# A change to a kernel

A Trainium2 kernel in raw Bass. Each change is traced through the code before it is run; then its result is given, and at the end why.

## The inputs

The reference program's inputs, by name, type and shape:

~~~text
L0_attn_x: float32 [8, 512, 128]
L0_attn_Wq: float32 [128, 128]
L0_attn_bq: float32 [128]
L0_attn_Wk: float32 [128, 128]
L0_attn_bk: float32 [128]
L0_attn_Wv: float32 [128, 128]
L0_attn_bv: float32 [128]
L0_attn_Wl: float32 [128, 128]
L0_attn_bl: float32 [128]
L0_attn_Wo: float32 [128, 128]
L0_attn_bo: float32 [128]
L0_ffn_w_router: float32 [128, 8]
L0_ffn_w1: float32 [8, 128, 512]
L0_ffn_b1: float32 [8, 512]
L0_ffn_w2: float32 [8, 512, 128]
L0_ffn_b2: float32 [8, 128]
L1_attn_W_in: float32 [128, 512]
L1_attn_W_conv: float32 [256, 1, 3]
L1_attn_W_xproj: float32 [256, 96]
L1_attn_W_dt: float32 [64, 256]
L1_attn_b_dt: float32 [256]
L1_attn_W_out: float32 [256, 128]
L1_attn_ln_g: float32 [256]
L1_attn_ln_b: float32 [256]
L1_ffn_router_w: float32 [128, 16]
L1_ffn_gate_w: float32 [16, 128, 64]
L1_ffn_up_w: float32 [16, 128, 64]
L1_ffn_down_w: float32 [16, 64, 128]
L1_ffn_shared_gate_w: float32 [128, 128]
L1_ffn_shared_up_w: float32 [128, 128]
L1_ffn_shared_down_w: float32 [128, 128]
~~~

## The kernel

This version passes the check below. Parts that the changes do not touch are left out, as marked.

~~~python
from contextlib import ExitStack
import concourse.bass as bass
from concourse import mybir
ALU = mybir.AluOpType
ACT = mybir.ActivationFunctionType
F32 = mybir.dt.float32
F32R = mybir.dt.float32r
BF16 = mybir.dt.bfloat16
AX_X = mybir.AxisListType.X
P = 128
B, T, E = 8, 512, 128
TILES = T // P
# ... lines 13 to 16 left out
H, HD = 16, 8
HG = 4
DI, DS, DTR = 256, 16, 64
DC = DI // P
# ... lines 21 to 24 left out
V_BDT, V_G, V_B = 44, 46, 48
NVEC = 50
N_ROWS, N_WEIGHTS = 9, 19
PHASES = ("moe0", "attn", "moe0", "moe1", "ssm", "moe1")
class Chain:
    def __init__(self, eng, sem, per):
        self.eng, self.sem, self.per, self.k, self.base = eng, sem, per, 0, 0
    def begin(self, n):
        self.base, self.k = n * self.per, 0
    def __call__(self, ins):
        self.k += 1
        ins.then_inc(self.sem, 1)
        self.eng.wait_ge(self.sem, self.base + self.k)
    def end(self):
        assert self.k == self.per, (self.k, self.per)
def build(nc, a, out, phases=PHASES):
    nc.disable_value_cache = True
    with ExitStack() as ctx:
# ... lines 43 to 46 left out
        bank = [ctx.enter_context(nc.psum_tensor(f"bank{i}", [P, 512], F32)) for i in range(8)]
# ... lines 48 to 60 left out
        vecs = sb("vecs", [P, NVEC])
# ... lines 62 to 91 left out
        def view(rows, cols, dt=F32, until=None):
            mem["count"] += 1
            return (until or mem[mem["now"]]).enter_context(nc.sbuf_tensor(f"shared{mem['count']}", [rows, cols], dt))[:, :]
# ... lines 95 to 106 left out
        def need(eng, semaphore, value):
            if not isinstance(value, int) or value > 0:
                eng.wait_ge(semaphore, value)
        def prior(b):
            return b - 1 if isinstance(b, int) else (b * (B - 3) + 1) // (B - 2)
        def flat(v):
            return v.rearrange("p a b -> p (a b)")
        def rsqrt(var_sem, k, done):
            nc.gpsimd.nop(nofuse=True)
            nc.gpsimd.tensor_scalar(var[:], mv[:, :, 1], EPS, None, ALU.add).then_inc(var_sem, 1)
            nc.gpsimd.wait_ge(var_sem, k + 1)
            nc.gpsimd.tensor_tensor(rs_y[:], var[:], neg_half[:], ALU.pow).then_inc(done, 1)
        def norm_a(v, f, b):
            chain = Chain(v, ln_chain, LN_STEPS)
# ... lines 121 to 130 left out
            nc.vector.nop(nofuse=True)
# ... lines 132 to 138 left out
        def norm_c(v, f, b):
# ... lines 140 to 142 left out
            for i in range(TILES):
                last = nc.vector.tensor_scalar(xn[:, i, :], x[:, i, :], mv[:, i, 0:1], rs_y[:, i:i + 1], ALU.subtract, ALU.mult)
# ... lines 145 to 151 left out
        def norm_act(f, par):
            nc.scalar.wait_ge(xnT_ps, f + 1)
            nc.scalar.copy(xnT[par][:], bank[7][:]).then_inc(xnT_ready, 1)
        def after_phases(eng, n):
            if n:
                eng.wait_ge(x_upd, B * n)
        def sequences(eng, body, c0=0):
            body(c0, 0, True, False)
            with eng.Fori(0, (B - 2) // 2) as i:
# ... lines 161 to 165 left out
        def load_weights(q):
# ... lines 167 to 181 left out
            for dst, src in weights:
                q.dma_start(dst, src).then_inc(w_loaded, 16)
            assert len(weights) == N_WEIGHTS
        moe_sems = {}
        def moe_phase(n, kind):
# ... lines 187 to 193 left out
            if kind not in moe_sems:
                moe_sems[kind] = {k: sem(f"moe{kind}_{k}") for k in names}
# ... lines 196 to 202 left out
            tmp = [view(P, T) for _ in range(2)]
            acc = [view(P, T) for _ in range(2)]
            xh, xl = ([view(P, T, F32R) for _ in range(2)] for _ in range(2))
            if kind == 0:
                RING = 2 * HC
                with ExitStack() as gone:
                    hid = [view(P, T, F32, gone) for _ in range(RING)]
                hl = [view(P, T, F32R) for _ in range(RING)]
                hh = [view(P, T, F32R) for _ in range(RING)]
                wh, wl_ = (view(P, NE0 * 2 * HID, F32R).rearrange("p (e k h) -> p e k h", e=NE0, k=2) for _ in range(2))
            else:
                hid = [view(P, T) for _ in range(5)]
                silu = [view(P, T) for _ in range(2)]
                gh, gl = (view(P, 2 * IT * P, F32R).rearrange("p (k j m) -> p k j m", k=2, j=IT) for _ in range(2))
# ... lines 217 to 237 left out
            def coef_act(b):
                nc.scalar.wait_ge(s["ct_ps"], b + 1)
                need(nc.scalar, s["row_loaded"], 16 * ROW_DMAS * b)
                nc.scalar.copy(coefT[0:ne, :], bank[6][0:ne, :]).then_inc(s["ct_sb"], 1)
            z, q, r, sel, th = (m[:, :, 0:ne] for m in (lg, rt_a, rt_b, rt_c, rt_th))
            def router_a(v, b):
                chain = Chain(v, s["rt_chain"], RT_STEPS)
# ... lines 245 to 249 left out
                nc.vector.tensor_tensor(z, ps, wide(rt_m), ALU.subtract).then_inc(s["z_ready"], 1)
# ... lines 251 to 255 left out
            def router_b(chain):
                chain(nc.vector.scalar_tensor_tensor(out=r, in0=sel, scalar=-BIG, in1=z, op0=ALU.mult, op1=ALU.add))
# ... lines 258 to 262 left out
                chain(nc.vector.tensor_tensor(sel, q, sel, ALU.add))
            def router_c(v, b, chain):
                v.wait_ge(s["th_ready"], b + 1)
                chain(nc.vector.tensor_scalar(r, th, -1.0, 1.0, ALU.mult, ALU.add))
                chain(nc.vector.reciprocal(r, r))
                chain(nc.vector.scalar_tensor_tensor(out=r, in0=th, scalar=1.0, in1=r, op0=ALU.add, op1=ALU.mult))
                chain(nc.vector.tensor_reduce(rt_n[:], r, AX_X, ALU.add))
# ... lines 270 to 284 left out
            def pool1(b, par, first_, last_):
# ... lines 286 to 288 left out
                for e in range(PAIRS):
                    need(nc.gpsimd, s["hid_ready"], PAIRS * (b - 1) + e + 1)
                    nc.gpsimd.nop(nofuse=True)
                    nc.gpsimd.partition_broadcast(coefB[:, e, :], row[0:1, 8 + e, :]).then_inc(s["bc_half"], 1)
                    nc.gpsimd.wait_ge(s["bc_half"], PAIRS * b + e + 1)
                    nc.gpsimd.nop(nofuse=True)
# ... lines 295 to 304 left out
            def back_dve(v, b):
                v.wait_ge(s["back_ready"], b + 1)
                nc.vector.tensor_tensor(flat(x_of(b % B)), bank[6][:], flat(x_of(b % B)), ALU.add).then_inc(x_upd, 1)
# ... lines 308 to 312 left out
            def xh_act(b, par):
                nc.scalar.wait_ge(xnT_ready, f0 + b + 1)
                nc.scalar.copy(xh[par][:], xnT[par][:]).then_inc(s["xh_ready"], 1)
            def xl_dve(v, b, par):
                v.wait_ge(s["xh_ready"], b + 1)
                nc.vector.tensor_tensor(xl[par][:], xnT[par][:], xh[par][:], ALU.subtract).then_inc(s["xl_ready"], 1)
# ... lines 319 to 325 left out
            def w_hi_act(e):
                nc.scalar.wait_ge(w_staged[e % 2], 32 * (occ * NE0 // 2 + e // 2 + 1))
                nc.scalar.copy(wh[:, e, :, :], staged[e % 2][:]).then_inc(s["w_hi"], 1)
            def w_lo_dve(v, e):
                v.wait_ge(s["w_hi"], NE0 * occ + e + 1)
                nc.vector.tensor_tensor(wl_[:, e, :, :], staged[e % 2][:], wh[:, e, :, :], ALU.subtract).then_inc(s["w_lo"], 1)
# ... lines 332 to 348 left out
            def gelu0(b, k):
# ... lines 350 to 352 left out
                nc.scalar.activation(hid[k % RING][:], bank[k % 4][:], ACT.Gelu_apprx_tanh,
                                     bias=vecs[:, V_B1 + k:V_B1 + k + 1]).then_inc(s["act_done"], 1)
            def hh_act(b, k):
                e, c = k // HC, k % HC
                nc.scalar.wait_ge(s["act_done"], CH * b + k + 1)
                nc.scalar.copy(hh[k % RING][:], hid[k % RING][:]).then_inc(s["hh_ready"], 1)
            def hl_dve(v, b, k):
# ... lines 360 to 366 left out
                nc.vector.tensor_tensor(hl[k % RING][:], hid[k % RING][:], hh[k % RING][:], ALU.subtract).then_inc(s["hl_ready"], 1)
            def combine0(v, b, par, e):
# ... lines 369 to 373 left out
                nc.vector.scalar_tensor_tensor(out=into[:], in0=bank[4 + e % 2][:], scalar=vecs[:, V_B2 + e:V_B2 + e + 1],
                                               in1=coefB[:, e, :], op0=ALU.add, op1=ALU.mult).then_inc(s["y_used"], 1)
            def mix_pool(b, par, e):
# ... lines 377 to 379 left out
                nc.gpsimd.tensor_tensor(acc[par][:], tmp[e % 2][:], acc[par][:], ALU.add).then_inc(s["mixed"], 1)
# ... lines 381 to 434 left out
            def pool0(b, par, first_, last_):
                nc.gpsimd.wait_ge(s["row_loaded"], 16 * (b + 1))
                for e in range(NE0):
                    need(nc.gpsimd, s["y_used"], NE0 * (b - 1) + e + 1)
                    nc.gpsimd.nop(nofuse=True)
# ... lines 440 to 455 left out
            def g_hi_act():
                for k, (j0, j1) in enumerate(SPLITS):
                    nc.scalar.copy(gh[:, :, j0:j1, :], gate_up[:, :, j0:j1, :]).then_inc(s["w_hi"], 1)
            def g_lo_dve(v, k):
                j0, j1 = SPLITS[k]
                v.wait_ge(s["w_hi"], 2 * occ + k + 1)
                nc.vector.tensor_tensor(gl[:, :, j0:j1, :], gate_up[:, :, j0:j1, :], gh[:, :, j0:j1, :],
                                        ALU.subtract).then_inc(s["w_lo"], 1)
# ... lines 464 to 472 left out
            def down1(b, par, j):
                if j == 0:
                    nc.tensor.wait_ge(s["gated"], IT * b + 1)
                    need(nc.tensor, s["acc_ready"], b - 1 if c0 else prior(b))
# ... lines 477 to 577 left out
                else:
                    c.wait_ge(w_loaded, 16 * N_WEIGHTS)
                    g_hi_act()
                router_act(c0)
                coef_act(c0)
                sequences(c, act0 if kind == 0 else act1, c0)
            def vector(v):
                after_phases(v, n)
                xl_dve(v, c0, 0)
                if kind == 0:
                    w_lo_dve(v, 0)
                    w_lo_dve(v, 1)
                else:
                    g_lo_dve(v, 0)
                    g_lo_dve(v, 1)
                router_dve(v, c0)
                sequences(v, lambda b, par, f, l: (dve0 if kind == 0 else dve1)(v, b, par, f, l), c0)
                if kind == 0:
                    combine0(v, c0 + B - 1, 1, NE0 - 2)
                    combine0(v, c0 + B - 1, 1, NE0 - 1)
                else:
                    weigh1(v, c0 + B - 1, 1, IT - 1)
                    sum1(v, c0 + B - 1, 1)
                back_dve(v, c0 + B - 1)
            def gpsimd(g):
                after_phases(g, n)
                sequences(g, pool0 if kind == 0 else pool1, c0)
                if kind == 0:
                    mix_pool(c0 + B - 1, 1, NE0 - 2)
                    mix_pool(c0 + B - 1, 1, NE0 - 1)
            def sync(q):
                if kind == 0:
                    load0(0)
                    load0(1)
                    if n == 0:
                        load_x_rest(q)
                after_phases(q, n)
                sequences(q, sync0 if kind == 0 else row_sp, c0)
            return {"tensor": tensor, "scalar": scalar, "vector": vector, "gpsimd": gpsimd, "sync": sync}
# ... lines 617 to 623 stand in the diff
            saved = {c: sem(f"p{n}_{c}_saved") for c in "qk"}
            ld = [[sem(f"p{n}_qk_loaded{i}{g}") for g in range(H // HG)] for i in range(2)]
            m_ld = [[sem(f"p{n}_m_loaded{i}{g}") for g in range(H // HG)] for i in range(2)]
            new_phase()
            qa = [view(P, H * T, BF16).rearrange("p (h t) -> p h t", h=H) for _ in range(2)]
            ka = [view(P, H * T, BF16).rearrange("p (h t) -> p h t", h=H) for _ in range(2)]
            v_all = view(P, B * TILES * H * (HD + 1)).rearrange("p (n h d) -> p n h d", h=H, d=HD + 1)
            v9 = [view(P, TILES * H * (HD + 1)).rearrange("p (n h d) -> p n h d", h=H, d=HD + 1) for _ in range(2)]
            new_part()
            q_sb, kk_sb, vv_sb, k_sb = (view(P, T) for _ in range(4))
            rest = {"q": view(P, T), "k": view(P, T)}
            parts = {c: [view(P, 3 * T, BF16).rearrange("p (j t) -> p j t", j=3) for _ in range(2)] for c in "qk"}
            new_part()
            probs = [view(P, HG * T).rearrange("p (h t) -> p h t", h=HG) for _ in range(2)]
            o_sb = view(P, T)
            o_tok = view(P, T).rearrange("p (i e) -> p i e", i=TILES)
            ot_sb = view(P, T)
            xbo = view(P, T)
            mneg = view(P, TILES * H).rearrange("p (i h) -> p i h", i=TILES)
            mrest = view(P, TILES * HG).rearrange("p (i h) -> p i h", i=TILES)
            mparts = view(P, TILES * 3 * HG, BF16).rearrange("p (i j h) -> p i j h", i=TILES, j=3)
            rec = view(P, TILES * HG).rearrange("p (i h) -> p i h", i=TILES)
            mT = [[view(3 * HG, T, BF16) for _ in range(H // HG)] for _ in range(2)]
            zero3, ones3 = view(3, T, BF16), view(3, T, BF16)
            scratch = {c: nc.dram_tensor(f"p{n}_{c}_parts", (B, 3, P, T), BF16, kind="Internal").ap() for c in "qk"}
            scale = float(HD) ** -0.5
            STEPS = (H // HG) * TILES
            def pe_a(b, par, first_, last_):
                x = xnT[par][:]
                nc.tensor.wait_ge(xnT_ready, f0 + b + 1)
                for i, (w, ps, sb_) in enumerate(((wq_p[:], "q_ps", "q_sb"), (wk[:], "kk_ps", "kk_sb"), (wv[:], "vv_ps", "vv_sb"))):
                    need(nc.tensor, s[sb_], b)
                    nc.tensor.matmul(bank[i][:], w, x, start=True, stop=True).then_inc(s[ps], 1)
                nc.tensor.wait_ge(s["kk_sb"], b + 1)
                need(nc.tensor, s["k_sb"], b)
                nc.tensor.matmul(bank[3][:], wl_p[:], kk_sb[:], start=True, stop=True).then_inc(s["k_ps"], 1)
                nc.tensor.wait_ge(s["vv_sb"], b + 1)
                need(nc.tensor, s["v_sb"], b)
                for i in range(TILES):
                    last = nc.tensor.matmul(bank[4][:, i * P:(i + 1) * P], vv_sb[:, i * P:(i + 1) * P], wl[:], start=True, stop=True)
                last.then_inc(s["v_ps"], 1)
                if not last_:
                    norm_pe(f0 + b + 1)
            def act_a(b, par, first_, last_):
                def biased(i, ps, dst, at, done, free, count):
                    nc.scalar.wait_ge(s[ps], b + 1)
                    need(nc.scalar, s[free], count)
                    nc.scalar.activation(dst[:], bank[i][:], ACT.Identity, bias=vecs[:, at:at + 1]).then_inc(s[done], 1)
                biased(1, "kk_ps", kk_sb, V_BK, "kk_sb", "k_ps", b)
# ... lines 673 to 693 stand in the diff
                    norm_c(v, f0 + b + 1, b + 1)
                v.wait_ge(s["v_ps"], b + 1)
                nc.vector.tensor_tensor(
                    v_all[:, bass.ds(b * TILES, TILES), :, 0:HD], bank[4][:].rearrange("p (i h d) -> p i h d", i=TILES, d=HD),
# ... lines 698 to 709 stand in the diff
                    nc.sync.dma_start(scratch[c][bass.ds(b, 1)].rearrange("o j p t -> p (o j) t"), parts[c][par][:]).then_inc(saved[c], 16)
            NLD = 7
            M0, M1 = 6 * HD, 6 * HD + 3
            GB = H // HG
            def load(b, par, g):
                q, k = (scratch[c][bass.ds(b, 1)].rearrange("o j (d h) t -> (o j d) h t", h=H)[:, g * HG:(g + 1) * HG, :] for c in "qk")
                hs = slice(g * HG, (g + 1) * HG)
                for r, j, w in ((0, 0, 3), (3, 1, 2), (5, 2, 1)):
                    src = q[j * HD:(j + 1) * HD].unsqueeze(0).to_broadcast([w, HD, HG, T])
                    nc.sync.dma_start(qa[par][r * HD:(r + w) * HD, hs, :], src).then_inc(ld[par][g], 16)
                for r, j, w in ((0, 0, 3), (3, 0, 2), (5, 0, 1)):
                    nc.sync.dma_start(ka[par][r * HD:(r + w) * HD, hs, :], k[j * HD:(j + w) * HD]).then_inc(ld[par][g], 16)
                nc.sync.dma_start(qa[par][M0:M1, hs, :], zero3.unsqueeze(1).to_broadcast([3, HG, T])).then_inc(ld[par][g], 16)
            def max_pe(b, par, t):
                h, i = t // TILES, t % TILES
                if t % (HG * TILES) == 0:
                    nc.tensor.wait_ge(ld[par][h // HG], 16 * NLD * (b // 2 + 1))
                need(nc.tensor, s["mx_read"], H * TILES * b + t - 1)
                nc.tensor.matmul(bank[t % 2][:], qa[par][:, h, i * P:(i + 1) * P], ka[par][:, h, :], start=True, stop=True).then_inc(s["mx_ready"], 1)
            def max_dve(v, b, t):
                h, i = t // TILES, t % TILES
                v.wait_ge(s["mx_ready"], H * TILES * b + t + 1)
                nc.vector.tensor_reduce(mneg[:, i, h:h + 1], bank[t % 2][:], AX_X, ALU.max, negate=True).then_inc(s["mx_read"], 1)
            def msplit_dve(v, b, g):
                chain = Chain(v, s["m_chain"], 3)
                chain.begin(b * (H // HG) + g)
                v.wait_ge(s["mx_read"], H * TILES * b + HG * TILES * (g + 1))
                need(v, s["mT_ps"], b * (H // HG) + g)
                m = mneg[:, :, g * HG:(g + 1) * HG]
                chain(nc.vector.tensor_copy(mparts[:, :, 0, :], m))
                chain(nc.vector.tensor_tensor(mrest[:], m, mparts[:, :, 0, :], ALU.subtract))
                chain(nc.vector.tensor_copy(mparts[:, :, 1, :], mrest[:]))
                chain.end()
                nc.vector.tensor_tensor(mparts[:, :, 2, :], mrest[:], mparts[:, :, 1, :], ALU.subtract).then_inc(s["m_split"], 1)
            def mT_pe(b, g):
                nc.tensor.wait_ge(s["m_split"], b * GB + g + 1)
                for i in range(TILES):
                    last = nc.tensor.transpose(bank[7][:].bitcast(BF16)[0:3 * HG, i * P:(i + 1) * P],
                                               mparts[:, i, :, :].rearrange("p j h -> p (j h)"), identb[:])
                last.then_inc(s["mT_ps"], 1)
            def mT_act(b, par, g):
                nc.scalar.wait_ge(s["mT_ps"], b * GB + g + 1)
                nc.scalar.copy(mT[par][g][:], bank[7][:].bitcast(BF16)[0:3 * HG, 0:T]).then_inc(s["mT_sb"], 1)
# ... lines 753 to 769 left out
            def av_pe(b, par, st):
                g, kt = st // TILES, st % TILES
                nc.tensor.wait_ge(s["exp_done"], H * TILES * b + HG * (st + 1))
                if st == 0:
                    nc.tensor.wait_ge(s["v9_ready"], b + 1)
# ... lines 775 to 780 left out
            def o_act(b, g):
                nc.scalar.wait_ge(s["av_done"], STEPS * b + TILES * (g + 1))
                need(nc.scalar, s["oT_ps"], GB * b + g)
                nc.scalar.copy(o_sb[:], bank[6][:]).then_inc(s["o_sb"], 1)
# ... lines 785 to 805 left out
            def ot_act(b):
                nc.scalar.wait_ge(s["otT_ps"], b + 1)
                nc.scalar.copy(ot_sb[:], bank[7][:]).then_inc(s["ot_sb"], 1)
# ... lines 809 to 813 left out
            def xbo_pool(b):
                need(nc.gpsimd, x_upd, f0 + b)
                nc.gpsimd.tensor_tensor(xbo[:], flat(x_of(b)), flat(bo_bc[:]), ALU.add).then_inc(s["x_bo"], 1)
            def z_dve(v, b):
                v.wait_ge(s["z_ready"], b + 1)
                v.wait_ge(s["x_bo"], b + 1)
                nc.vector.tensor_tensor(flat(x_of(b)), bank[7][:], xbo[:], ALU.add).then_inc(x_upd, 1)
# ... lines 821 to 899 left out
            def pool_b(b, par, first_, last_):
                need(nc.gpsimd, s["av_done"], STEPS * prior(b))
                nc.gpsimd.nop(nofuse=True)
                nc.gpsimd.tensor_copy(v9[par][:].rearrange("p n h d -> p (n h d)"),
                                      v_all[:, bass.ds(b * TILES, TILES), :, :].rearrange("p n h d -> p (n h d)")).then_inc(s["v9_ready"], 1)
                xbo_pool(b)
            def tensor(t):
# ... lines 907 to 910 left out
                nc.tensor.wait_ge(s["k_sb"], B)
                nc.tensor.wait_ge(s["q_sb"], B)
                nc.tensor.wait_ge(s["vv_sb"], B)
                nc.tensor.wait_ge(s["v_sb"], B)
                nc.tensor.wait_ge(s["zeroed"], 6)
                nc.tensor.wait_ge(s["qk_ones"], 32)
# ... lines 917 to 931 left out
            def scalar(c):
                after_phases(c, n)
                sequences(c, act_a)
                nc.scalar.wait_ge(s["q_split"], B)
                nc.scalar.wait_ge(s["k_split"], B)
                nc.scalar.wait_ge(s["v_ps"], B)
                for c_ in "qk":
                    nc.scalar.wait_ge(saved[c_], 16 * B)
# ... lines 940 to 945 left out
            def vector(v):
                after_phases(v, n)
                v.wait_ge(tables_ready, 2)
                for m in (qa[0], ka[0]):
                    nc.vector.memset(m[:], 0.0).then_inc(s["zeroed"], 1)
                nc.vector.memset(bank[6][:], 0.0).then_inc(s["zeroed"], 1)
                nc.vector.memset(v_all[:, :, :, HD:], 1.0).then_inc(s["zeroed"], 1)
                sequences(v, lambda b, par, f, l: dve_a(v, b, par, f, l))
                for c_ in "qk":
                    v.wait_ge(saved[c_], 16 * B)
                v.wait_ge(s["v_ps"], B)
                v.wait_ge(s["k_split"], B)
                nc.vector.memset(zero3, 0.0).then_inc(s["m_consts"], 1)
                nc.vector.memset(ones3, 1.0).then_inc(s["m_consts"], 1)
# ... lines 960 to 964 left out
                o_dve(v, B - 1, GB - 1)
                z_dve(v, B - 1)
                norm_a(v, f0 + B, 0)
                norm_c(v, f0 + B, 0)
            def gpsimd(g):
                g.wait_ge(w_loaded, 16 * N_WEIGHTS)
                g.partition_broadcast(bl_bc[:], bl_bc[0:1, :])
                for i in range(TILES):
                    last = g.partition_broadcast(bo_bc[:, TILES - 1 - i, :], bo_bc[0:1, 0, :])
                for w, w_p in ((wq, wq_p), (wl, wl_p)):
                    last = g.tensor_copy(w_p[:].rearrange("p (d h) -> p d h", d=HD), w[:].rearrange("p (h d) -> p d h", d=HD))
                last.then_inc(tables_ready, 1)
                after_phases(g, n)
                for m in (qa[1], ka[1]):
                    nc.gpsimd.memset(m[:], 0.0).then_inc(s["zeroed"], 1)
                sequences(g, pool_a)
                nc.gpsimd.wait_ge(s["v_sb"], B)
                nc.gpsimd.wait_ge(s["q_split"], B)
                for c_ in "qk":
                    nc.gpsimd.wait_ge(saved[c_], 16 * B)
                sequences(g, pool_b)
                norm_b(f0 + B)
            def sync(q):
                after_phases(q, n)
                sequences(q, sp_a)
                for c_ in "qk":
                    q.wait_ge(saved[c_], 16 * B)
                q.wait_ge(s["zeroed"], 6)
                q.wait_ge(s["m_consts"], 2)
                for m in ka:
                    q.dma_start(m[M0:M1, :, :], ones3.unsqueeze(1).to_broadcast([3, H, T])).then_inc(s["qk_ones"], 16)
                for i in range(2):
                    for g in range(GB):
                        load(i, i, g)
                for g in range(GB - 1):
                    m_sp(0, 0, g)
                sequences(q, sp_b)
            return {"tensor": tensor, "scalar": scalar, "vector": vector, "gpsimd": gpsimd, "sync": sync}
# ... lines 1003 to 1009 stand in the diff
            z_all = view(P, DC * B * T).rearrange("p (c b t) -> p c b t", c=DC, b=B)
            dtlo_all = view(DTR, B * T).rearrange("p (b t) -> p b t", b=B)
            decays = view(1, B * T).rearrange("p (b t) -> p b t", b=B)
            c_all = view(P, B * TILES * DS).rearrange("p (n d) -> p n d", d=DS)
            bs_all = view(P, TILES * B).rearrange("p (i b) -> p i b", i=TILES)
            s_tok = view(P, B * TILES).rearrange("p (b i) -> p b i", b=B)
            decay8, state8 = view(B, T), view(B, T)
            new_part()
            xs_pad = [view(P, T + 2) for _ in range(DC)]
            conv = [view(P, T) for _ in range(DC)]
            xs = [[view(P, T) for _ in range(DC)] for _ in range(2)]
# ... lines 1021 to 1027 stand in the diff
            new_part()
            y = view(P, TILES * DS).rearrange("p (i d) -> p i d", i=TILES)
            yn = view(P, T)
            yg = [view(P, T) for _ in range(DC)]
            yz = [[view(P, T) for _ in range(DC)] for _ in range(2)]
            at_bc, n_bc = DTR, 2 * DS + 1
            def pe_1(b, par, first_, last_):
                nc.tensor.wait_ge(xnT_ready, f0 + b + 1)
                for c in range(DC):
                    need(nc.tensor, s["xs_sb"], DC * b)
                    nc.tensor.matmul(bank[c][:], w_in[:, c * P:(c + 1) * P], xnT[par][:], start=True, stop=True).then_inc(s["xs_ps"], 1)
                for c in range(DC):
                    need(nc.tensor, s["z_act"], DC * b)
                    nc.tensor.matmul(bank[2 + c][:], w_in[:, DI + c * P:DI + (c + 1) * P], xnT[par][:], start=True, stop=True).then_inc(s["xs_ps"], 1)
                if not first_:
                    x_proj(b - 1, 1 - par)
                if not last_:
                    norm_pe(f0 + b + 1)
            def x_proj(b, par):
                nc.tensor.wait_ge(s["xs_act"], DC * (b + 1))
                for c in range(DC):
                    last = nc.tensor.matmul(bank[4][0:DTR, :], w_x[:, c, 0:DTR], xs[par][c][:], start=(c == 0), stop=(c == DC - 1))
                last.then_inc(s["dtlo_ps"], 1)
                for i in range(TILES):
                    for c in range(DC):
                        last = nc.tensor.matmul(bank[5 + par][:, i * n_bc:(i + 1) * n_bc], xs[par][c][:, i * P:(i + 1) * P],
                                                w_x[:, c, at_bc:], start=(c == 0), stop=(c == DC - 1))
                last.then_inc(s["bc_ps"], 1)
            def xs_act(b, par):
                for c in range(DC):
                    nc.scalar.wait_ge(s["conv"], DC * b + c + 1)
                    nc.scalar.activation(xs[par][c][:], conv[c][:], ACT.Silu).then_inc(s["xs_act"], 1)
            def dtlo_act(b):
                nc.scalar.wait_ge(s["dtlo_ps"], b + 1)
                nc.scalar.copy(dtlo_all[:, bass.ds(b, 1), :], bank[4][0:DTR, :]).then_inc(s["dtlo_sb"], 1)
            def act_1(b, par, first_, last_):
                if not first_:
                    xs_act(b - 1, 1 - par)
                for c in range(DC):
                    nc.scalar.wait_ge(s["xs_ps"], 2 * DC * b + c + 1)
                    need(nc.scalar, s["conv"], DC * (b - 1) + c + 1)
                    nc.scalar.copy(xs_pad[c][:, 1:T + 1], bank[c][:]).then_inc(s["xs_sb"], 1)
# ... lines 1070 to 1076 left out
            def conv_dve(chain, v, b, c):
# ... lines 1078 to 1080 left out
                chain(nc.vector.tensor_scalar(conv[c][:], xs_pad[c][:, 1:T + 1], w[1], None, ALU.mult))
                chain(nc.vector.scalar_tensor_tensor(out=conv[c][:], in0=xs_pad[c][:, 0:T], scalar=w[0], in1=conv[c][:],
                                                     op0=ALU.mult, op1=ALU.add))
                nc.vector.scalar_tensor_tensor(out=conv[c][:], in0=xs_pad[c][:, 2:T + 2], scalar=w[2], in1=conv[c][:],
                                               op0=ALU.mult, op1=ALU.add).then_inc(s["conv"], 1)
            def bs_dve(v, b, par):
                chain = Chain(v, s["bs_chain"], 2)
                chain.begin(b)
                v.wait_ge(s["bc_ps"], b + 1)
                nc.vector.tensor_copy(bcx[:], bank[5 + par][:, 0:TILES * n_bc].rearrange("p (i n) -> p i n", i=TILES)).then_inc(s["bc_sb"], 1)
                v.wait_ge(s["bc_sb"], b + 1)
                chain(nc.vector.tensor_tensor(bx[:], bcx[:, :, 0:DS], bcx[:, :, 2 * DS:].to_broadcast([P, TILES, DS]), ALU.mult))
                chain(nc.vector.tensor_reduce(bs_all[:, :, bass.ds(b, 1)], bx[:], AX_X, ALU.add))
                chain.end()
                nc.vector.tensor_copy(c_all[:, bass.ds(b * TILES, TILES), :], bcx[:, :, DS:2 * DS]).then_inc(s["bs"], 1)
                v.wait_ge(s["bs"], b + 1)
            def dve_1(v, b, par, first_, last_):
                if not last_:
                    norm_a(v, f0 + b + 1, b + 1)
                chain = Chain(v, s["conv_chain"], 2 * DC)
                chain.begin(b)
                conv_dve(chain, v, b, 0)
                if not last_:
                    norm_c(v, f0 + b + 1, b + 1)
                for c in range(1, DC):
                    conv_dve(chain, v, b, c)
                chain.end()
                if not first_:
                    bs_dve(v, b - 1, 1 - par)
            def pe_2(b, par, first_, last_):
                for c in range(DC):
                    need(nc.tensor, s["e_sb"], prior(b))
                    last = nc.tensor.matmul(bank[2 * par + c][:], w_dt[:, c * P:(c + 1) * P],
                                            dtlo_all[:, bass.ds(b, 1), :].rearrange("p o t -> p (o t)"), start=True, stop=True)
                last.then_inc(s["dt_ps"], 1)
                if not first_:
                    mean_pe(b - 1, 1 - par)
            def mean_pe(b, par):
                nc.tensor.wait_ge(s["dsum"], b + 1)
# ... lines 1120 to 1134 stand in the diff
                nc.scalar.wait_ge(s["e_sb"], b + 1)
                need(nc.scalar, s["dsum"], b)
                nc.scalar.activation(ln_t[:], e_t[:], ACT.Ln, bias=1.0).then_inc(s["ln"], 1)
            def decay_act(b, par):
                nc.scalar.wait_ge(s["dm_ps"], b + 1)
                nc.scalar.activation(decays[0:1, bass.ds(b, 1), :], bank[4 + par][0:1, :], ACT.Exp, scale=-1.0).then_inc(s["decay"], 1)
# ... lines 1141 to 1150 stand in the diff
                nc.vector.tensor_tensor(d[:], d[:], ln_t[:, 1, :], ALU.add).then_inc(s["dsum"], 1)
            def dve_4a(v, b):
                chain = Chain(v, s["y_chain"], 2)
                chain.begin(b)
                chain(nc.vector.tensor_tensor(y[:], c_all[:, bass.ds(b * TILES, TILES), :],
                                              s_tok[:, bass.ds(b, 1), :].rearrange("p o i -> p (o i)").unsqueeze(2).to_broadcast([P, TILES, DS]),
                                              ALU.mult))
                for i in range(TILES):
                    last = nc.vector.bn_stats(stats[:, i, :], y[:, i, :])
                chain(last)
                nc.vector.nop(nofuse=True)
                for i in range(TILES):
# ... lines 1163 to 1168 stand in the diff
                    last = nc.vector.tensor_scalar(yn[:, i * P:(i + 1) * P].rearrange("p (r d) -> p r d", d=DS),
                                                   y[:, i, :].unsqueeze(1).to_broadcast([P, P // DS, DS]),
                                                   mv[:, i, 0:1], rs_y[:, i:i + 1], ALU.subtract, ALU.mult)
                last.then_inc(s["yn"], 1)
                v.wait_ge(s["yn"], b + 1)
            def dve_4b(v, b, par):
                for c in range(DC):
                    v.wait_ge(s["yg"], DC * b + c + 1)
                    need(v, s["z_ready"], prior(b))
                    nc.vector.tensor_tensor(yz[par][c][:], yg[c][:], z_all[:, c, bass.ds(b, 1), :].rearrange("p o t -> p (o t)"),
                                            ALU.mult).then_inc(s["yz"], 1)
            def dve_4c(v, b, par):
                v.wait_ge(s["z_ready"], b + 1)
                nc.vector.tensor_tensor(flat(x_of(b)), bank[2 + par][:], flat(x_of(b)), ALU.add).then_inc(x_upd, 1)
            def dve_4(v, b, par, first_, last_):
                if not last_:
                    dve_4a(v, b + 1)
# ... lines 1186 to 1191 stand in the diff
                for i in range(TILES):
                    last = nc.tensor.transpose(bank[par][:, i * P:(i + 1) * P], yn[:, i * P:(i + 1) * P], ident[:])
                last.then_inc(s["ynT_ps"], 1)
                if not first_:
                    z_pe4(b - 1, 1 - par)
            def z_pe4(b, par):
                nc.tensor.wait_ge(s["yz"], DC * (b + 1))
                need(nc.tensor, x_upd, f0 + b - 1)
                for i in range(TILES):
                    for c in range(DC):
                        last = nc.tensor.matmul(bank[2 + par][:, i * P:(i + 1) * P], yz[par][c][:, i * P:(i + 1) * P], w_out[:, c, :],
                                                start=(c == 0), stop=(c == DC - 1))
                last.then_inc(s["z_ready"], 1)
            def act_4(b, par, first_, last_):
                nc.scalar.wait_ge(s["ynT_ps"], b + 1)
                for c in range(DC):
                    need(nc.scalar, s["yz"], DC * (b - 1) + c + 1)
                    nc.scalar.activation(yg[c][:], bank[par][:], ACT.Identity, bias=vecs[:, V_B + c:V_B + c + 1],
                                         scale=vecs[:, V_G + c:V_G + c + 1]).then_inc(s["yg"], 1)
            def tensor(t):
                after_phases(t, n)
                t.wait_ge(w_loaded, 16 * N_WEIGHTS)
                sequences(t, pe_1)
                x_proj(B - 1, 1)
                nc.tensor.wait_ge(s["dtlo_sb"], B)
                nc.tensor.wait_ge(s["z_act"], DC * B)
                nc.tensor.wait_ge(s["bs"], B)
                sequences(t, pe_2)
                mean_pe(B - 1, 1)
                for i in range(TILES):
                    last = nc.tensor.transpose(bank[6][0:B, i * P:(i + 1) * P], bs_all[:, i, :], ident[:])
                last.then_inc(s["bs_ps"], 1)
                nc.tensor.wait_ge(s["scanned"], 1)
                for i in range(TILES):
                    last = nc.tensor.transpose(bank[6][:, i * B:(i + 1) * B], state8[:, i * P:(i + 1) * P], ident[0:B, 0:B])
                last.then_inc(s["s_ps"], 1)
                sequences(t, pe_4)
                z_pe4(B - 1, 1)
                norm_pe(f0 + B)
            def scalar(c):
                after_phases(c, n)
                nc.scalar.wait_ge(s["edges"], 2 * DC)
                sequences(c, act_1)
                xs_act(B - 1, 1)
                dtlo_act(B - 1)
                nc.scalar.wait_ge(s["bc_ps"], B)
                nc.scalar.wait_ge(s["bs"], B)
                sequences(c, act_2)
                decay_act(B - 1, 1)
                nc.scalar.wait_ge(s["dm_ps"], B)
                sequences(c, act_4)
                norm_act(f0 + B, 0)
            def vector(v):
                after_phases(v, n)
                v.wait_ge(w_loaded, 16 * N_WEIGHTS)
                for c in range(DC):
                    for e in (0, T + 1):
                        nc.vector.memset(xs_pad[c][:, e:e + 1], 0.0).then_inc(s["edges"], 1)
                v.wait_ge(s["edges"], 2 * DC)
                sequences(v, lambda b, par, f, l: dve_1(v, b, par, f, l))
                bs_dve(v, B - 1, 1)
                v.wait_ge(s["xs_act"], DC * B)
                v.wait_ge(s["bs"], B)
                v.wait_ge(s["bc_ps"], B)
                sequences(v, lambda b, par, f, l: dve_2(v, b, par, f, l))
                v.wait_ge(s["bs_ps"], 1)
                v.wait_ge(s["decay_rows"], 16)
                nc.vector.tensor_tensor_scan(state8[:], decay8[:], bank[6][0:B, :], 0.0, ALU.mult, ALU.add).then_inc(s["scanned"], 1)
                v.wait_ge(s["s_ps"], 1)
                nc.vector.tensor_copy(s_tok[:].rearrange("p b i -> p i b"),
                                      bank[6][:, 0:TILES * B].rearrange("p (i b) -> p i b", i=TILES)).then_inc(s["s_tok"], 1)
                v.wait_ge(s["s_tok"], 1)
# ... lines 1264 to 1269 stand in the diff
                norm_c(v, f0 + B, 0)
            def y_pool(b, par, first_, last_):
                nc.gpsimd.wait_ge(s["y_mv"], b + 1)
                rsqrt(s["y_var"], b, s["y_rs"])
            def gpsimd(g):
                after_phases(g, n)
                sequences(g, lambda b, par, f, l: None if l else norm_b(f0 + b + 1))
                sequences(g, y_pool)
                norm_b(f0 + B)
            def sync(q):
                q.wait_ge(s["decay"], B)
                q.dma_start(decay8[:], decays[0:1, :, :]).then_inc(s["decay_rows"], 16)
            return {"tensor": tensor, "scalar": scalar, "vector": vector, "gpsimd": gpsimd, "sync": sync}
        make = {"attn": attn_phase, "ssm": ssm_phase, "moe0": lambda n: moe_phase(n, 0), "moe1": lambda n: moe_phase(n, 1)}
        plan = [make[p](n) for n, p in enumerate(phases)]
        new_phase()
        block = ctx.enter_context(nc.Block())
        ov = out.rearrange("b (i p) e -> p (b i) e", p=P)
        r1 = lambda v: v.rearrange("(o n) -> o n", o=1)
        @block.sync
        def _(q):
            q.dma_start(x_res[:, 0:TILES, :], xv[:, 0:TILES, :]).then_inc(x_first, 16)
            q.dma_start(wr0[:], a["L0_ffn_w_router"]).then_inc(x_first, 16)
            rows = [
                (V_B1, a["L0_ffn_b1"].rearrange("e (c p) -> (e c) p", p=P)), (V_B2, a["L0_ffn_b2"]),
                (V_BK, r1(a["L0_attn_bk"])), (V_BV, r1(a["L0_attn_bv"])),
                (V_BDT, a["L1_attn_b_dt"].rearrange("(c p) -> c p", p=P)),
                (V_G, a["L1_attn_ln_g"].rearrange("(c p) -> c p", p=P)),
                (V_B, a["L1_attn_ln_b"].rearrange("(c p) -> c p", p=P))]
            for at, v in rows:
                q.dma_start(vec_rows[at:at + v.shape[0], :], v).then_inc(rows_loaded, 16)
            for at, v in ((V_BQ, a["L0_attn_bq"]), (V_BL, a["L0_attn_bl"])):
                q.dma_start(vec_rows[at:at + 1, :].rearrange("o (d h) -> o d h", d=HD),
                            v.rearrange("(o h d) -> o d h", o=1, d=HD),
                            allow_slow_non_contiguous=True).then_inc(rows_loaded, 16)
            assert len(rows) + 2 == N_ROWS
            if phases[0] != "moe0":
                load_x_rest(q)
# ... lines 1308 to 1316 left out
        def _(g):
# ... lines 1318 to 1332 left out
        def _(c):
            c.wait_ge(vecs_ps, 1)
            nc.scalar.copy(vecs[:], bank[0][:, 0:NVEC]).then_inc(vecs_ready, 1)
# ... lines 1336 to 1339 left out
        def _(v):
# ... lines 1341 to 1348 left out
        def _(t):
# ... lines 1350 to 1376 left out
~~~

## The check

Each version is built for the chip and then run in the instruction-level simulator with its race detector on. The run must end, and the outputs must be finite and agree with the reference within bounds. A version can fail by a data race, a semaphore race, a deadlock, NaN or inf, wrong values, a read of memory that it has not written, or a refusal by the build. The simulator fills memory that was never written with NaN and refuses most reads of bytes that still belong to an earlier tile.

## Change 1, to the kernel above

~~~diff
--- before.py
+++ after.py
@@ -617,7 +617,7 @@
         def attn_phase(n):
             f0 = B * n
             names = ("q_ps", "kk_ps", "vv_ps", "k_ps", "v_ps", "q_sb", "kk_sb", "vv_sb", "k_sb", "v_sb", "q_split", "k_split",
-                     "q_chain", "k_chain", "zeroed", "m_consts", "qk_ones", "v9_ready", "mx_ready", "mx_read", "m_chain",
+                     "q_chain", "k1", "k_rest", "k2", "zeroed", "m_consts", "qk_ones", "v9_ready", "mx_ready", "mx_read", "m_chain",
                      "m_split", "mT_ps", "mT_sb", "st_ready", "exp_done", "av_done", "o_sb", "oT_ps", "o_tok", "o_chain",
                      "otT_ps", "ot_sb", "z_ready", "x_bo")
             s = {k: sem(f"p{n}_{k}") for k in names}
@@ -673,21 +673,35 @@
                 biased(2, "vv_ps", vv_sb, V_BV, "vv_sb", "v_ps", b)
                 biased(0, "q_ps", q_sb, V_BQ, "q_sb", "q_split", b)
                 biased(3, "k_ps", k_sb, V_BL, "k_sb", "k_split", b)
+                k1_act(b, par)
                 if not last_:
                     norm_act(f0 + b + 1, 1 - par)
-            def split(eng, c, src, b, par):
-                eng.wait_ge(s[c + "_sb"], b + 1)
-                need(eng, saved[c], 16 * b)
-                chain = Chain(eng, s[c + "_chain"], 3)
+                k2_act(b, par)
+            def split_q(v, b, par):
+                v.wait_ge(s["q_sb"], b + 1)
+                need(v, saved["q"], 16 * b)
+                chain = Chain(v, s["q_chain"], 3)
                 chain.begin(b)
-                p_, r = parts[c][par], rest[c]
-                eng.nop(nofuse=True)
-                chain(eng.tensor_copy(p_[:, 0, :], src[:]))
-                chain(eng.tensor_tensor(r[:], src[:], p_[:, 0, :], ALU.subtract))
-                eng.nop(nofuse=True)
-                chain(eng.tensor_copy(p_[:, 1, :], r[:]))
+                p_, r = parts["q"][par], rest["q"]
+                chain(nc.vector.tensor_copy(p_[:, 0, :], q_sb[:]))
+                chain(nc.vector.tensor_tensor(r[:], q_sb[:], p_[:, 0, :], ALU.subtract))
+                chain(nc.vector.tensor_copy(p_[:, 1, :], r[:]))
                 chain.end()
-                eng.tensor_tensor(p_[:, 2, :], r[:], p_[:, 1, :], ALU.subtract).then_inc(s[c + "_split"], 1)
+                nc.vector.tensor_tensor(p_[:, 2, :], r[:], p_[:, 1, :], ALU.subtract).then_inc(s["q_split"], 1)
+            def k1_act(b, par):
+                nc.scalar.wait_ge(s["k_sb"], b + 1)
+                need(nc.scalar, saved["k"], 16 * b)
+                nc.scalar.copy(parts["k"][par][:, 0, :], k_sb[:]).then_inc(s["k1"], 1)
+            def k2_act(b, par):
+                nc.scalar.wait_ge(s["k_rest"], b + 1)
+                nc.scalar.copy(parts["k"][par][:, 1, :], rest["k"][:]).then_inc(s["k2"], 1)
+            def split_k(b, par):
+                nc.gpsimd.wait_ge(s["k1"], b + 1)
+                need(nc.gpsimd, s["k_split"], b)
+                nc.gpsimd.tensor_tensor(rest["k"][:], k_sb[:], parts["k"][par][:, 0, :], ALU.subtract).then_inc(s["k_rest"], 1)
+                nc.gpsimd.wait_ge(s["k2"], b + 1)
+                nc.gpsimd.tensor_tensor(parts["k"][par][:, 2, :], rest["k"][:], parts["k"][par][:, 1, :],
+                                        ALU.subtract).then_inc(s["k_split"], 1)
             def dve_a(v, b, par, first_, last_):
                 if not last_:
                     norm_a(v, f0 + b + 1, b + 1)
@@ -698,12 +712,11 @@
                     bl_bc[:].rearrange("p (h d) -> p h d", d=HD).unsqueeze(1).to_broadcast([P, TILES, H, HD]),
                     ALU.add).then_inc(s["v_sb"], 1)
                 need(v, s["q_split"], b)
-                split(nc.vector, "q", q_sb, b, par)
+                split_q(v, b, par)
             def pool_a(b, par, first_, last_):
                 if not last_:
                     norm_b(f0 + b + 1)
-                need(nc.gpsimd, s["k_split"], b)
-                split(nc.gpsimd, "k", k_sb, b, par)
+                split_k(b, par)
             def sp_a(b, par, first_, last_):
                 for c in "qk":
                     nc.sync.wait_ge(s[c + "_split"], b + 1)
@@ -1003,7 +1016,7 @@
         def ssm_phase(n):
             f0 = B * n
             names = ("xs_ps", "xs_sb", "edges", "conv_chain", "conv", "xs_act", "z_act", "dtlo_ps", "dtlo_sb", "bc_ps", "bc_sb",
-                     "bs_chain", "bs", "dt_ps", "relu", "e_sb", "ln", "dsum_chain", "dsum", "dm_ps", "decay", "decay_rows",
+                     "bs_chain", "bs", "dt_ps", "relu", "abs", "e_sb", "ln", "dsum_chain", "dsum", "dm_ps", "decay", "decay_rows",
                      "bs_ps", "scanned", "s_ps", "s_tok", "y", "y_chain", "y_mv", "y_var", "y_rs", "yn", "ynT_ps", "yg", "yz", "z_ready")
             s = {k: sem(f"p{n}_{k}") for k in names}
             new_phase()
@@ -1021,7 +1034,7 @@
             bcx = view(P, TILES * (2 * DS + 1)).rearrange("p (i n) -> p i n", i=TILES)
             bx = view(P, TILES * DS).rearrange("p (i d) -> p i d", i=TILES)
             new_part()
-            relu_t = [view(P, DC * T).rearrange("p (c t) -> p c t", c=DC) for _ in range(2)]
+            relu_t = view(P, DC * T).rearrange("p (c t) -> p c t", c=DC)
             e_t = view(P, DC * T).rearrange("p (c t) -> p c t", c=DC)
             ln_t = view(P, DC * T).rearrange("p (c t) -> p c t", c=DC)
             dsum_t = [view(P, T) for _ in range(2)]
@@ -1120,15 +1133,11 @@
                 nc.tensor.matmul(bank[4 + par][0:1, :], w_x[:, 0, DTR + 2 * DS:], dsum_t[par][:], start=True, stop=True).then_inc(s["dm_ps"], 1)
             def act_2(b, par, first_, last_):
                 nc.scalar.wait_ge(s["dt_ps"], b + 1)
-                need(nc.scalar, s["dsum"], prior(b))
-                for c in range(DC):
-                    bias = vecs[:, V_BDT + c:V_BDT + c + 1]
-                    nc.scalar.activation(relu_t[par][:, c, :], bank[2 * par + c][:], ACT.Relu, bias=bias).then_inc(s["relu"], 1)
                 need(nc.scalar, s["ln"], b)
                 for c in range(DC):
                     bias = vecs[:, V_BDT + c:V_BDT + c + 1]
-                    nc.scalar.activation(e_t[:, c, :], bank[2 * par + c][:], ACT.Abs, bias=bias).then_inc(s["relu"], 1)
-                nc.scalar.wait_ge(s["relu"], 2 * DC * (b + 1))
+                    nc.scalar.activation(e_t[:, c, :], bank[2 * par + c][:], ACT.Abs, bias=bias).then_inc(s["abs"], 1)
+                nc.scalar.wait_ge(s["abs"], DC * (b + 1))
                 nc.scalar.activation(e_t[:], e_t[:], ACT.Exp, scale=-1.0).then_inc(s["e_sb"], 1)
                 if not first_:
                     decay_act(b - 1, 1 - par)
@@ -1141,10 +1150,14 @@
             def dve_2(v, b, par, first_, last_):
                 chain = Chain(v, s["dsum_chain"], 2)
                 chain.begin(b)
-                v.wait_ge(s["relu"], 2 * DC * b + DC)
+                v.wait_ge(s["dt_ps"], b + 1)
+                for c in range(DC):
+                    nc.vector.tensor_scalar(relu_t[:, c, :], bank[2 * par + c][:], vecs[:, V_BDT + c:V_BDT + c + 1], 0.0, ALU.add,
+                                            ALU.max).then_inc(s["relu"], 1)
+                v.wait_ge(s["relu"], DC * (b + 1))
                 need(v, s["dm_ps"], prior(b))
                 d = dsum_t[par]
-                chain(nc.vector.tensor_tensor(d[:], relu_t[par][:, 0, :], relu_t[par][:, 1, :], ALU.add))
+                chain(nc.vector.tensor_tensor(d[:], relu_t[:, 0, :], relu_t[:, 1, :], ALU.add))
                 v.wait_ge(s["ln"], b + 1)
                 chain(nc.vector.tensor_tensor(d[:], d[:], ln_t[:, 0, :], ALU.add))
                 chain.end()
@@ -1163,6 +1176,7 @@
                     last = nc.vector.bn_aggr(mv[:, i, :], stats[:, i, :])
                 last.then_inc(s["y_mv"], 1)
                 chain.end()
+            def yn_dve(v, b):
                 v.wait_ge(s["y_rs"], b + 1)
                 need(v, s["ynT_ps"], b)
                 for i in range(TILES):
@@ -1186,6 +1200,8 @@
                 dve_4b(v, b, par)
                 if not first_:
                     dve_4c(v, b - 1, 1 - par)
+                if not last_:
+                    yn_dve(v, b + 1)
             def pe_4(b, par, first_, last_):
                 nc.tensor.wait_ge(s["yn"], b + 1)
                 need(nc.tensor, s["yg"], DC * prior(b))
@@ -1264,6 +1280,7 @@
                 v.wait_ge(s["dm_ps"], B)
                 v.wait_ge(s["decay"], B)
                 dve_4a(v, 0)
+                yn_dve(v, 0)
                 sequences(v, lambda b, par, f, l: dve_4(v, b, par, f, l))
                 dve_4c(v, B - 1, 1)
                 norm_a(v, f0 + B, 0)
~~~

### Trace

1. The hunks in order.
- Attention names: `k_chain` goes; `k1`, `k_rest`, `k2` come.
- `act_a` gains `k1_act` and `k2_act`. `split` becomes `split_q` on VectorE, and the k split is shared between ScalarE (two bf16 copies) and GpSimd (two subtracts). Touches `k_sb`, `rest["k"]`, `parts["k"][par]`, `saved["k"]`, `k_split`.
- `dve_a` calls `split_q`; `pool_a` calls `split_k`, with the `k_split` wait moved inside.
- SSM names: `abs` is added.
- `relu_t` shrinks from two buffers to one of shape [128, 2, 512].
- `act_2` loses the Relu loop and the `dsum` wait at `prior(b)`; Abs now counts on `abs`.
- `dve_2` computes the relu itself from `bank[2 * par + c]`, after `dt_ps`.
- `dve_4a` is cut in two; `yn_dve` is called at the end of `dve_4` and after `dve_4a(v, 0)`. Touches `y`, `mv`, `rs_y`, `yn`, `y_rs`, `ynT_ps`.

2. k split, read-after-write. For b=0: `biased(3, ...)` writes `k_sb` and raises `k_sb` to 1. `k1_act` waits `k_sb >= 1` and writes `parts["k"][0][:, 0, :]`, `k1` = 1. GpSimd waits `k1 >= 1`, writes `rest["k"]`, `k_rest` = 1. `k2_act` waits `k_rest >= 1`, writes part 1, `k2` = 1. GpSimd waits `k2 >= 1`, writes part 2, `k_split` = 1. The second subtract reads `rest["k"]`, written by GpSimd itself; it is covered through `k_rest` then `k2`. Each of the three semaphores rises once per b from one engine, so the values b+1 (1, 4 at b=3, 8 at b=7) are unambiguous.

3. k split, write-after-read. Can `k_sb` for b+1 be overwritten while b still reads it? `biased(3, "k_ps", k_sb, V_BL, "k_sb", "k_split", b)` needs `k_split >= b`, which follows both readers (the `k1` copy and the first subtract). `rest["k"]` is rewritten after `need(nc.gpsimd, s["k_split"], b)`, which follows `k2_act(b-1)` and the last subtract. `parts["k"][par]` is rewritten after `saved["k"] >= 16 * b` on ScalarE; GpSimd's write to part 2 follows `k2`, hence that same wait. `sp_a` waits `k_split >= b + 1` before its DMA, and that value follows all three part writes.

4. k split, deadlock? ScalarE order for b: `k1_act(b)`, `norm_act(f0+b+1)`, `k2_act(b)`. GpSimd order: `norm_b(f0+b+1)`, `split_k(b)`. `norm_act` waits on `xnT_ps`, from `norm_pe`, which on the printed lines sits after `norm_c` and `norm_b`; none of these is behind `k2`. `k2_act` needs `k_rest`, which needs only `k1`, already issued. The bodies of `norm_b` and `norm_pe` are left out. No cycle appears in the printed waits.

5. Legality. ScalarE copies fp32 SBUF to bf16 SBUF; GpSimd reads and writes SBUF only. `split_q` keeps three `chain` steps against `Chain(v, s["q_chain"], 3)`, so `end()` holds. In `dve_2`, `tensor_scalar` takes one PSUM tensor input, an fp32 pointer scalar from `vecs` and an immediate, and writes SBUF; that is a legal operand set for VectorE. `relu_t` shrinks, so space cannot grow.

6. `relu_t` as one buffer. Writer and reader are both VectorE. Read after write: `v.wait_ge(s["relu"], DC * (b + 1))`, values 2, 8 at b=3, 16 at b=7, matching two increments per trip now that ScalarE no longer counts on `relu`. Write after read: the add that reads `relu_t` in trip b is a `chain` step, so VectorE waits for its completion before trip b+1 writes. The removed `dsum` wait on ScalarE guarded `relu_t[par]`, which ScalarE no longer writes. `e_t` is still guarded by `need(nc.scalar, s["ln"], b)`, and `abs` reaches 2(b+1) before Exp.

7. Who reads `bank[2 * par + c]` now, and in what order? `pe_2` raises `dt_ps` to b+1 on its last matmul. For b=0, par=0:
- ScalarE: `wait_ge(s["dt_ps"], 1)`, `need(ln, 0)` emits nothing, then Abs reads `bank[0][:]` and `bank[1][:]`.
- VectorE: `wait_ge(s["dt_ps"], 1)`, then `tensor_scalar` reads `bank[0][:]` and `bank[1][:]`.
Both engines are released by the same increment and read the same whole bank, all four quadrants, in the same order c=0, c=1. Does a wait separate them? `dve_2` waits on `dt_ps`, `relu`, `dm_ps`, `dsum_chain`, `ln`; the `ln` wait comes after the PSUM reads. `act_2` waits on `dt_ps`, `ln` of trip b-1, `abs`, `e_sb`, `dm_ps >= b` (in `decay_act`), `dsum >= b`; none follows VectorE's reads of trip b. Before the change only ScalarE read these banks. The Trainium skill, page "PSUM — Partial Sum Buffer", states that two engines on one bank and quadrant at once raise `PSUM_COLLISION`, reads against reads included, and that PSUM must be guarded by bank, not by address. The pair is unordered in every trip, b=0 to 7: a bank conflict.

8. Does TensorE overwrite the bank under VectorE's read? `pe_2(b)` waits `e_sb >= prior(b)` = b-1, which covers ScalarE's reads of trip b-2, the last user of the same parity. For VectorE: `pe_2(b-1)` ends with `mean_pe(b-2)`, which waits `dsum >= b-1`, raised at the end of `dve_2(b-2)` after the `relu` wait. For b=2: `mean_pe(0)` inside `pe_2(1)` waits `dsum >= 1`, ahead of the writes to banks 0 and 1 in `pe_2(2)`. For b=7: `mean_pe(5)` waits `dsum >= 6`. This hazard is closed by the wait in `mean_pe`.

9. Moved `yn_dve`. Order on VectorE in trip b: `dve_4a(b+1)`, `dve_4b(b)`, `dve_4c(b-1)`, `yn_dve(b+1)`. `yn_dve(b+1)` waits `y_rs >= b+2` and `ynT_ps >= b+1`, as it did inside `dve_4a`. `dve_4b(b)` needs `yg` of b, from `ynT_ps` b+1, from `yn >= b+1`, raised in the previous trip (or by `yn_dve(v, 0)` for b=0). `dve_4c(b-1)` needs `z_pe4(b-1)`, which follows the transposes of `pe_4(b)` and needs `yz` of b-1: all earlier. `y` and `mv` are rewritten by `dve_4a(b+2)` only after `v.wait_ge(s["yn"], b + 1)` at the end of `yn_dve`. `rs_y` is rewritten by GpSimd after the next `y_mv`, which follows that wait. `yn` rises 8 times: once before the loop and in trips 0 to 6. The counts agree with `pe_4`.

10. Weighing. The attention changes, the single `relu_t`, the TensorE overwrite and the `yn_dve` move each close on a printed wait, and no operand looks illegal. Step 7 does not close: ScalarE and VectorE read the same PSUM banks with only a common producer wait, on every schedule, from trip 0 of the SSM phase. The remaining doubt is whether the detector reports a read against a read; the check lists bank conflicts among data races. The version is expected to fail with a PSUM bank conflict on `bank[0]` between the Abs of `act_2` and the `tensor_scalar` of `dve_2`.

Verdict before the run: it fails with a data race (chance of passing: 14 in 100).

### Result

The version failed with a data race.

~~~text
PsumBankConflict: PSUM bank conflict (core 0): Activation READ(bank0) and the earlier DVE READ(bank0) both use PSUM bank 0, partitions 0-31, and nothing orders them: the earlier instruction is DVE instruction #2757 and engine Activation is only synchronized with DVE instructions through #2756.
Prior Instruction I-21600 : DVE TensorScalarPtr wait:S[p4_dt_ps]>=1 out=[dt.float32@shared150_set:[[1024, 128], [1, 512]]] in=[dt.float32@bank0_set:[[512, 128], [1, 512]], dt.float32@vecs_set+44:[[50, 128], [1, 1]], 0] op0=AluOpType.add reverse0=False op1=AluOpType.max reverse1=False apply_transpose=False is_tensor_scalar_addr=False is_scalar_tensor_tensor=False is_tensor_tensor_scan=False negate_second_output=False  update:S[p4_relu]++1
Current Instruction I-10718 : ACT Activation wait:S[p4_dt_ps]>=1 out=[dt.float32@shared151_set:[[1024, 128], [1, 512]]] in=[dt.float32@bank0_set:[[512, 128], [1, 512]], dt.float32@vecs_set+44:[[50, 128], [1, 1]], 1, 0] func=ActivationFunctionType.Abs  update:S[p4_abs]++1
~~~

## Trying a fix

Step 7 found this fault: DVE #2757 is the new `tensor_scalar` on bank 0, Activation I-10718 is Abs, and both wait only for `p4_dt_ps` >= 1. One read must follow the other; `abs` already counts the finished Abs reads, so VectorE can wait for it.

~~~diff
--- before.py
+++ after.py
@@ -1151,5 +1151,5 @@
                 chain = Chain(v, s["dsum_chain"], 2)
                 chain.begin(b)
-                v.wait_ge(s["dt_ps"], b + 1)
+                v.wait_ge(s["abs"], DC * (b + 1))
                 for c in range(DC):
                     nc.vector.tensor_scalar(relu_t[:, c, :], bank[2 * par + c][:], vecs[:, V_BDT + c:V_BDT + c + 1], 0.0, ALU.add,
~~~

Both Abs reads of trip b complete before VectorE touches their banks, and they themselves follow `dt_ps`. The next use of that parity follows `dsum` through `mean_pe`. Abs needs only the matmuls and `ln` of the previous trip, so no cycle appears. `abs` rises twice per trip, to 16. The remaining risk is a fault that the stop at this phase hid, in the moved `yn_dve` or the last phase. Chance of passing: 88 in 100.

The patched version passed the check.

The run confirms that the wait on `abs` orders the two reads and the check finds no further fault behind them; it was not run on a chip. The patch cures the fault but orders more than needed: the wait for `DC * (b + 1)` before the loop also holds VectorE's read of the c=0 bank behind Abs of the c=1 bank. That overlap is given up. The relu stays on VectorE.

## Why change 1 failed

The rule that decides the case comes from the Trainium skill, page "PSUM — Partial Sum Buffer": two engines may not use one bank and quadrant at once, two reads included. Before the change Relu and Abs both ran on ScalarE, so one engine read these banks.

A chip would be harmed too: that page reports `PSUM_COLLISION`, status 1004, and mostly wrong data for colliding readers when the two overlap.

The trace in hindsight. Step 7 decided it, with the right pair, bank and trip. One value in step 8 is loose: "`e_sb >= prior(b)` = b-1". For a non-integer b the formula gives (1·5+1)//6 = 1 at b=1, not 0; it gives b-1 for b=2 to 6. Whether b=1 takes that form depends on left-out lines of `sequences`; the wait would be stricter, so the closure stands. Step 4 rested on the left-out bodies of `norm_b` and `norm_pe`. Its claim that `k_rest` "needs only `k1`" is too narrow: `split_k` also waits `k_split >= b`, which GpSimd raised itself in the trip before, and except in the last trip it runs behind `norm_b`. Step 10 is wrong that the check lists bank conflicts among data races: the printed check does not name them, and only the result puts this one in that class. The message settles the doubt of step 10: the detector reports a read against a read. The trace named no second fault, and the patched version keeps the code of steps 2 to 5 and 9, and in steps 6 and 8 the `relu_t` buffer and the waits that guard it and the banks.

To carry over. When one reader of a PSUM bank moves to another engine, list every access by another engine to the same bank and quadrant, in this trip or any other, and find the waits that order it against the moved read; a shared wait on the producing matmul orders neither reader against the other.
